# Cross-attention over gathered unmasked keys, then a quantized LoRA feed-forward layer

A Trainium2 kernel in raw Bass, and a series of changes to it. Each change is traced through the code, then its result is given.

The fast path walks 128 attention tiles, 16 slots for each of 8 batches, while the projections of the next batch and the output tail of earlier tiles are threaded between them. The Tensor engine issues score, projection and tail matmuls into PSUM; three banks, `p_item`, rotate over a numbered list of items, and `p_scores` holds two score tiles. The Scalar engine writes fp16 high halves and the exponentials, the Vector engine writes low halves, row maxima and normalised outputs, and the Pool engine splits the probabilities and finishes layer-norm statistics. SBUF buffers such as `lora`, `oT_hi` and `attn` are views into one arena handed out by `Layout`. Every order between engines is an explicit semaphore count, chiefly `item_made`, `item_hi`, `item_done`, `scored`, `max_made` and `exp_made`.

## The inputs

The reference program's inputs, by name, type and shape:

~~~text
x: float32 [8, 512, 256]
ctx_1024: float32 [8, 1024, 256]
mask_1x1xSxS2_bk1: bool [1, 1, 512, 1024]
L0_xattn_w_q: float32 [256, 1024]
L0_xattn_w_k: float32 [256, 1024]
L0_xattn_w_v: float32 [256, 1024]
L0_xattn_w_o: float32 [1024, 256]
L0_ffn_kernel: float32 [256, 256]
L0_ffn_bias: float32 [256]
L0_ffn_a: float32 [256, 16]
L0_ffn_b: float32 [16, 256]
~~~

## The kernel

This version passes the check below. Parts that the changes do not touch are left out, as marked.

~~~python
import concourse.bass as bass
from concourse import mybir
from contextlib import ExitStack
fp32 = mybir.dt.float32
fp16 = mybir.dt.float16
i32 = mybir.dt.int32
u8 = mybir.dt.uint8
ALU = mybir.AluOpType
ACT = mybir.ActivationFunctionType
AX = mybir.AxisListType
P = 128
EPS = 1e-5
QMAX = 7.0
ROUND = 1.5 * 2.0 ** 23
LOWEST = -3.0e38
MASKED = -1.0e30
WINDOW = 160
REST = WINDOW - P
GROUP = P // REST
WS = 64.0
def xattn_ffn(nc, x, ctx_in, mask, w_q, w_k, w_v, w_o, kern, bias, lora_a, lora_b, out):
    B, S, D = x.shape
    K = ctx_in.shape[1]
    HD = w_q.shape[1]
    DH = 64
    H = HD // DH
    R = lora_a.shape[1]
    ST, KT, DT, HT = S // P, K // P, D // P, HD // P
    NG = H // GROUP
    PV_BEHIND, HALF_BUFS, TURN_BUFS = 3, 3, 4
    SCALE = DH ** -0.5
    F_EXP = SCALE / (WS * WS)
# ... lines 33 to 40 left out
    with es:
        def sb(name, shape, dt=fp32):
            return es.enter_context(nc.sbuf_tensor(name, shape, dt))
        def sem(name):
            return es.enter_context(nc.semaphore(name))
# ... lines 46 to 63 left out
        ARENA = 186 * 1024
# ... lines 65 to 68 left out
            def take(self, shape, dt=fp32):
                n = 1
                for s in shape:
                    n *= s
                words = n if dt in (fp32, i32) else n // 2
                a = arena[:, self.at:self.at + words]
                self.at += words
                assert self.at * 4 <= ARENA, self.at * 4
                if dt != fp32:
                    a = a.bitcast(dt)
                names = [f"a{i}" for i in range(len(shape))]
                if len(shape) == 1:
                    return a
                return a.rearrange(f"p ({' '.join(names)}) -> p {' '.join(names)}",
                                   **{m: s for m, s in zip(names[1:], shape[1:])})
# ... lines 84 to 139 left out
        vs_lo = f.take([H, DH + 1], fp16)
        an = Layout()
        an.at = f.at
        mask_h = an.take([ST, K], fp16)
        key_no = an.take([K], fp16)
# ... lines 145 to 149 left out
        pT = [f.take([3, GROUP, P], fp16) for _ in range(TURN_BUFS)]
        neg_max = [f.take([GROUP]) for _ in range(2)]
        inv_sum = [f.take([GROUP]) for _ in range(2)]
        f_raw.at = f.at
        raw_w = [raw_q, raw_k, raw_v, f_raw.take([DT * HD])]
        attn = [f.take([HD]) for _ in range(2)]
        lora_at = Layout()
        lora_at.at = f.at
        lora = lora_at.take([DT, D])
        oT_hi = f.take([HT, P], fp16)
        oT_lo = f.take([HT, P], fp16)
        x1 = f.take([D])
        x1b = [f.take([D]) for _ in range(2)]
        x2 = f.take([D])
        x2T_hi = f.take([DT, P], fp16)
# ... lines 165 to 173 left out
        t_stats = f.take([6])
        t_mv = f.take([2])
        t_var = f.take([1])
        t_minus = f.take([1])
        t_rstd = f.take([1])
        t_shift = f.take([1])
        MIXED, FIRST, END, START, T0, T1, T2, SLOT, HEAD = 0, 1, 2, 3, 4, 5, 6, 8, 10
        KEEP, REST_KEEP, REST_ROW, LEAD, SHORT = 11, 12, 13, 14, 15
        ps_a = es.enter_context(nc.psum_tensor("ps_a", [P, 2, 1024], fp32))
        gp_s = ps_a
        ps_b = [es.enter_context(nc.psum_tensor(f"ps_b{i}", [P, 512], fp32)) for i in range(4)]
        gp_t = ps_b[0:2]
        gp_o, gp_w = ps_b[2], ps_b[3]
        p_scores = [ps_a[:, i, :].rearrange("p (i n) -> p i n", i=2) for i in range(2)]
        p_max = [p_scores[i][:, 0, 2 * WINDOW:2 * WINDOW + GROUP] for i in range(2)]
        p_out = ps_b[0]
        p_lora, p_bias = ps_b[0], ps_a[:, 1, 512:1024]
        p_item = ps_b[1:4]
        p_max_row, p_max_all = ps_a[0:1, 1, 0:P], ps_a[:, 1, 256:257]
        ident_made = sem("ident_made")
        consts_made = sem("consts_made")
        w_loaded = sem("w_loaded")
        ffn_loaded = sem("ffn_loaded")
        mask_loaded = sem("mask_loaded")
        mask_cast = sem("mask_cast")
# ... lines 199 to 279 left out
        ITEMS = []
# ... lines 281 to 293 left out
        NI = len(ITEMS)
        assert NI % 2 == 0
        NU = ST * H
        TAIL = 5
        def item_evacuation(eng, kind, i, j, src, copy, scale_copy):
# ... lines 299 to 304 left out
            if kind == "k":
                return copy(g_kT[:, i, j * 512:(j + 1) * 512], src[:, :])
            n = 512 // DH
            return copy(g_v[:, i, j * n:(j + 1) * n, 0:DH], src[:, :].rearrange("p (h d) -> p h d", h=n))
        NS = ST * NG
        NT = B * ST
        LAST = B * NS
        SLOTS = LAST + 3 * NG
        LANES = 3
        QUADS = B // GROUP
        PROJ = [["c", "x0"], [], ["x1"], ["k0", "k1"],
                ["k2", "k3"], [], ["q0"], ["q1"],
                ["q2", "q3"], [], ["q4"], ["q5"],
                ["q6", "q7"], [], ["v0"], ["v1"]]
        QUAD_ITEMS = {5: "h", 7: "r0", 11: "r1"}
        FIRST_PROJ = [["c", "x0"], ["x1"], ["k0", "k1"], ["k2"],
                      ["k3", "q0"], ["q1"], ["q2"], ["q3", "q4"],
                      ["q5"], [], ["q6"], ["q7", "v0"],
                      ["v1"], [], [], []]
        DEEP = 4
        LATE = [[("n", 3)], [("w", 2)], [("f", 3), ("o0", 1)], [("o1", 1)]]
        K_TILES = 2
        AHEAD = ["x0", "x1"] + [f"q{i}" for i in range(6)]
        ALL_PROJ = AHEAD + ["h", "c", "q6", "k0", "q7", "k1", "k2", "k3", "v0", "v1", "r0", "r1"]
        SPLIT = ("o0", "o1", "n")
        def slot_items(k):
            proj = list((FIRST_PROJ if k < NS else PROJ)[k % NS]) if k < LAST - NS else []
            if k % (NS * GROUP) // NS == 2 and k < LAST - GROUP * NS and k % NS in QUAD_ITEMS:
                proj.append(QUAD_ITEMS[k % NS])
            late = [(name, k // NG - back) for name, back in LATE[k % NG] if 0 <= k // NG - back < NT]
            return proj, late
        items_at, hi_at = [len(ALL_PROJ)], [len(ALL_PROJ)]
        for k in range(SLOTS):
            proj, late = slot_items(k)
            assert len(proj) + len(late) <= LANES
            items_at.append(items_at[k] + len(proj) + len(late))
            hi_at.append(hi_at[k] + len(proj) + sum(name in SPLIT for name, _ in late))
        class Slot:
            def __init__(self, k):
                self.k = k
                self.u, self.batch, self.par = k % NS, k // NS, k // NS % 2
                self.t, self.g = self.u // NG, self.u % NG
                self.proj, self.late = slot_items(k)
                self.norm_ahead = k < LAST - 2 * NS
            def before(self):
                return Slot(self.k - 1)
            def bank(self, i):
                return (items_at[self.k] + i) % LANES
            def item(self, i, more=0):
                return items_at[self.k] + i + more
            def hi_item(self, i, more=0):
                return hi_at[self.k] + i + more
        class Start:
            k, batch, par, proj = -1, -1, 1, ALL_PROJ
            def item(self, i, more=0):
                return i + more
            hi_item = item
            def bank(self, i):
                return i % LANES
        W_ORDER = (0, 1, 2, 3)
        def split_low(eng, i):
            eng.wait_ge(scaled, W_ORDER.index(i) + 1)
            eng.tensor_tensor(w_lo[i], raw_w[i], w_hi[i], ALU.subtract).then_inc(split_lo[i], 1)
        def split_query_low(eng, part):
            def cols(w):
                return w.rearrange("p (t n) -> p t n", t=DT)[:, :, part * HD // 2:(part + 1) * HD // 2]
            eng.wait_ge(scaled, 1)
            eng.tensor_tensor(cols(w_lo[0]), cols(raw_w[0]), cols(w_hi[0]), ALU.subtract).then_inc(split_lo[0], 1)
        def ffn_grid(dve):
            def link(ins, done):
                ins.then_inc(ffn_steps, 1)
                dve.wait_ge(ffn_steps, done)
# ... lines 377 to 380 left out
        def ffn_weights(dve):
            def link(ins, done):
                ins.then_inc(ffn_steps, 1)
                dve.wait_ge(ffn_steps, done)
            link(nc.vector.tensor_scalar(ffn_w[:, :, :], ffn_t[:, :, :], ROUND, QMAX, ALU.subtract, ALU.min), 4)
            link(nc.vector.tensor_scalar(ffn_t[:, :, :], ffn_w[:, :, :], -8.0, ffn_scale[:, 2:3], ALU.max, ALU.mult), 5)
            dve.wait_ge(lora_copied, 1)
            nc.vector.tensor_tensor(ffn_w[:, :, :], ffn_t[:, :, :], lora, ALU.add).then_inc(ffn_made, 1)
        def rest_ready(batch):
            quad = batch // GROUP
            if quad == 0:
                return ALL_PROJ.index("h") + 1
            k = (quad * GROUP - 2) * NS + next(u for u in QUAD_ITEMS if QUAD_ITEMS[u] == "h")
            return items_at[k] + slot_items(k)[0].index("h") + 1
        def values_ready(batch):
            quad = batch // GROUP
            if quad == 0:
                return ALL_PROJ.index("r1") + 1
            k = (quad * GROUP - 2) * NS + next(u for u in QUAD_ITEMS if QUAD_ITEMS[u] == "r1")
            return items_at[k] + slot_items(k)[0].index("r1") + 1
        def fast_sp(sp):
            def turn_probs(k):
                sp.wait_ge(p_lo_made, k + 1)
                if k >= TURN_BUFS:
                    sp.wait_ge(pv_made, k - TURN_BUFS + 1)
                sp.dma_start_transpose(
                    pT[k % TURN_BUFS].rearrange("p i h q -> p (i h) q"),
                    p_half[k % HALF_BUFS].rearrange("p i h q -> p (i h q)")).then_inc(turned[k % TURN_BUFS], 16)
            def rest_values(batch):
                sp.wait_ge(item_done, values_ready(batch))
                if batch >= 2:
                    sp.wait_ge(pv_made, (batch - 1) * NS)
                rows = slice(REST * (batch % GROUP), REST * (batch % GROUP + 1))
                for i, src in enumerate((vs_hi, vs_lo, vs_hi)):
                    sp.dma_start(vr[batch % 2][REST * i:REST * (i + 1)], src[rows]).then_inc(vr_loaded[batch % 2], 16)
            def slot(s):
                if s.k < LAST:
                    turn_probs(s.k)
                if s.k == 0:
                    sp.wait_ge(keep_made, 1)
                    sp.wait_ge(zeros_made, 5)
                    rest_values(0)
                if s.u == 4 and s.batch + 1 < B:
                    rest_values(s.batch + 1)
                if s.u == (4 if s.batch == 0 else 1) and s.norm_ahead:
                    sp.wait_ge(xn_made, ST * (s.batch + 2))
                    sp.dma_start(x_in, x_v[s.batch + 2]).then_inc(x_loaded, 16)
                tile = s.k // NG - 1
                if s.g == 2 and 0 <= tile < NT:
                    if tile >= 2:
                        sp.wait_ge(t_var_made, tile - 1)
                    sp.dma_start(x_res[:, tile % 2], xt_v[tile]).then_inc(res_loaded[tile % 2], 16)
                tile = s.k // NG - 3
                if s.g == 3 and 0 <= tile:
                    sp.wait_ge(out_made, tile + 1)
                    sp.dma_start(outt_v[tile], y[:, tile % 2]).then_inc(out_stored[tile % 2], 16)
            for k in range(SLOTS):
                slot(Slot(k))
            for i in range(2):
                sp.wait_ge(out_stored[i], 16 * (NT // 2 + 1))
        def gather(b):
                nc.gpsimd.indirect_dma_start(
# ... lines 443 to 450 left out
        def fast_pool(pool):
            def norm(n):
                pool.wait_ge(ln_var_made, n)
                nc.gpsimd.tensor_tensor(ln_rstd, ln_var, neg_half[:, :], ALU.pow).then_inc(ln_pow_made, 1)
                pool.wait_ge(ln_pow_made, n - 1)
                nc.gpsimd.tensor_tensor(ln_shift, ln_minus, ln_rstd, ALU.mult).then_inc(ln_rstd_made, 1)
            def rest_parts(i):
                return p_half[i][:, 2].rearrange("p e (c k) -> p e c k", c=P // REST)
            def split_probs(k):
                pool.wait_ge(exp_made, k + 1)
                if k >= HALF_BUFS:
                    old = k - HALF_BUFS
                    pool.wait_ge(turned[old % TURN_BUFS], 16 * (old // TURN_BUFS + 1))
                main, rest = probs[k % 2][:, :, 0:P], probs[k % 2][:, :, P:WINDOW]
                hi_main, lo_main = p_half[k % HALF_BUFS][:, 0], p_half[k % HALF_BUFS][:, 1]
                rests = rest_parts(k % HALF_BUFS)
                nc.gpsimd.tensor_copy(hi_main, main).then_inc(p_hi_made, 1)
                nc.gpsimd.tensor_copy(rests[:, :, 0:2, :], rest.unsqueeze(2).broadcast_to([P, GROUP, 2, REST])) \
                    .then_inc(p_hi_made, 1)
                pool.wait_ge(p_hi_made, 2 * k + 1)
                nc.gpsimd.tensor_tensor(lo_main, main, hi_main, ALU.subtract)
                pool.wait_ge(p_hi_made, 2 * k + 2)
                nc.gpsimd.tensor_tensor(rests[:, :, 2, :], rest, rests[:, :, 0, :], ALU.subtract).then_inc(p_lo_made, 1)
            gather(1)
            for i in range(HALF_BUFS):
                nc.gpsimd.memset(rest_parts(i)[:, :, 3, :], 0.0)
            split_low(nc.gpsimd, 3)
            norm(2)
            def slot(s):
                if s.k < LAST - 1:
                    split_probs(s.k)
                if s.k == LAST - 2:
                    split_probs(LAST - 1)
                tile = s.k // NG - 2
                if s.g == 2 and 0 <= tile < NT:
                    pool.wait_ge(t_var_made, tile + 1)
                    nc.gpsimd.tensor_tensor(t_rstd, t_var, neg_half[:, 0:1], ALU.pow).then_inc(t_pow_made, 1)
                    pool.wait_ge(t_pow_made, tile + 1)
                    nc.gpsimd.tensor_tensor(t_shift, t_minus, t_rstd, ALU.mult).then_inc(t_rstd_made, 1)
                    nc.gpsimd.tensor_tensor(x1b[tile % 2], x1, bias_all[:, :], ALU.add).then_inc(x1b_made, 1)
                if s.u == 1 and s.norm_ahead:
                    pool.wait_ge(item_made, ALL_PROJ.index("c") + 1 if s.batch == 0 else items_at[s.k - 1 - NS] + 1)
                    gather(s.batch + 2)
                if s.u == 2 and s.batch % GROUP == 1 and s.batch < B - GROUP:
                    pool.wait_ge(item_made, rest_ready(s.batch))
                    gather_rest(s.batch // GROUP + 1)
                if s.u == 11 and s.norm_ahead:
                    norm(s.batch + 3)
            for k in range(SLOTS):
# ... lines 500 to 503 left out
        def rescale(act, i):
            act.wait_ge(split_hi, W_ORDER.index(i) + 1)
            nc.scalar.activation(raw_w[i], raw_w[i], ACT.Copy, scale=WS).then_inc(scaled, 1)
        def fast_act(act):
            def item(s, i, name):
# ... lines 509 to 512 left out
                if kind == "c":
                    own = slice(REST * ((s.batch + 1) % GROUP), REST * ((s.batch + 1) % GROUP + 1))
                    ins = nc.scalar.activation(cT_hi[:, :, 0:P], bank[:, 0:D].rearrange("p (d k) -> p d k", d=DT),
                                               ACT.Copy)
                    act.wait_ge(item_done, rest_ready(s.batch + 1))
                    nc.scalar.activation(cT_hi[:, :, P:WINDOW], rT_hi[:, :, own], ACT.Copy)
                    ins = nc.scalar.activation(cT_lo[:, :, P:WINDOW], rT_lo[:, :, own], ACT.Copy)
# ... lines 520 to 543 left out
                ins.then_inc(item_hi, 1)
            def exps(k):
                act.wait_ge(max_made, k + 1)
                if k >= 2:
                    act.wait_ge(p_lo_made, k - 1)
                for h in range(GROUP):
                    ins = nc.scalar.activation(probs[k % 2][:, h, :],
                                               p_scores[k % 2][:, h % 2, h // 2 * WINDOW:(h // 2 + 1) * WINDOW],
                                               ACT.Exp, bias=neg_max[k % 2][:, h:h + 1], scale=F_EXP)
                ins.then_inc(exp_made, 1)
            def norm_apply(t, n):
                act.wait_ge(ln_rstd_made, n)
                nc.scalar.activation(xn[:, t, :], x_in[:, t, :], ACT.Identity, bias=ln_shift[:, t:t + 1],
                                     scale=ln_rstd[:, t:t + 1]).then_inc(xn_made, 1)
            def tail_item(s, i, name):
                act.wait_ge(item_made, s.item(i, 1))
                bank = p_item[s.bank(i)]
                if name == "n":
                    ins = nc.scalar.activation(x2T_hi.rearrange("p t q -> p (t q)"), bank[:, 0:D], ACT.Copy)
                else:
                    m = slice(HT // 2 * int(name[1]), HT // 2 * (int(name[1]) + 1))
                    ins = nc.scalar.activation(oT_hi[:, m, :].rearrange("p t q -> p (t q)"), bank[:, :], ACT.Copy)
                ins.then_inc(item_hi, 1)
            s = Start()
            for i, name in enumerate(ALL_PROJ):
                if i < len(AHEAD):
                    continue
                item(s, i, name)
                if name == "k0":
                    act.wait_ge(rows_made, 2)
                    for par in range(2):
                        nc.scalar.activation(v_hi[par][:, :, DH], ones_h[:, 0:H], ACT.Copy, scale=span[:, KEEP:KEEP + 1])
                    nc.scalar.activation(vs_hi[:, :, DH], ones_h[:, 0:H], ACT.Copy,
                                         scale=span[:, REST_KEEP:REST_KEEP + 1]).then_inc(keep_made, 1)
                if name == "k1":
                    exps(0)
                if name == "k3":
                    exps(1)
                if name in ("v1", "r1"):
                    half = int(name == "r1")
                    for t in range(ST // 2 * half, ST // 2 * (half + 1)):
                        norm_apply(t, 2)
                    exps(2 + half)
            def slot(s):
                for name, tile in s.late:
                    if name == "n":
                        act.wait_ge(t_rstd_made, tile + 1)
                        nc.scalar.activation(x2, x1, ACT.Identity, bias=t_shift[:, :], scale=t_rstd[:, :]) \
                            .then_inc(x2_made, 1)
                if DEEP - 1 <= s.k < LAST - 1:
                    exps(s.k + 1)
                if s.k == 4:
                    act.wait_ge(ffn_made, 1)
                    nc.scalar.activation(f_ffn_hi, ffn_w[:, :, :], ACT.Copy).then_inc(split_hi, 1)
                for i, name in enumerate(s.proj):
                    item(s, i, name)
                for i, (name, _) in enumerate(s.late):
                    if name in SPLIT:
                        tail_item(s, len(s.proj) + i, name)
                if s.norm_ahead and s.u >= NS - ST:
                    norm_apply(s.u - (NS - ST), s.batch + 3)
            for k in range(SLOTS):
                slot(Slot(k))
        def fast_dve(dve):
            links = [0]
            def link(ins):
                links[0] += 1
                ins.then_inc(f_chain, 1)
                dve.wait_ge(f_chain, links[0])
# ... lines 613 to 615 left out
            def norm_stats(t, n):
                dve.wait_ge(x_loaded, n)
                ins = nc.vector.bn_stats(ln_stats[:, t, :], x_in[:, t, :])
                if t == ST - 1:
                    link(ins)
            def norm_var():
                nc.vector.memset(wait_slot[:, :], 0.0)
                for t in range(ST):
                    ins = nc.vector.bn_aggr(ln_mv[:, t, :], ln_stats[:, t, :])
                link(ins)
                nc.vector.tensor_scalar(ln_minus, ln_mv[:, :, 0], -1.0, None, ALU.mult)
                nc.vector.tensor_scalar(ln_var, ln_mv[:, :, 1], EPS, None, ALU.add).then_inc(ln_var_made, 1)
            def item(s, i, name):
# ... lines 629 to 658 left out
                else:
                    ins = nc.vector.tensor_tensor(f_q[par][:, 1, j, :], bank[:, :], f_q[par][:, 0, j, :],
                                                  ALU.subtract)
                ins.then_inc(item_done, 1)
            def maxima(k):
                dve.wait_ge(scored, k + 1)
                link(nc.vector.tensor_reduce(
                    p_max[k % 2].rearrange("p (i e) -> p e i", e=2),
                    p_scores[k % 2][:, :, 0:2 * WINDOW].rearrange("p e (i k) -> p e i k", i=2), AX.X, ALU.max,
                    negate=True))
                nc.vector.tensor_scalar(neg_max[k % 2], p_max[k % 2], F_EXP, None, ALU.mult).then_inc(max_made, 1)
            for i, name in enumerate(ALL_PROJ):
                if i < len(AHEAD) - 2:
                    continue
                item(start, i, name)
                if name == "k1":
                    maxima(0)
                if name == "k2":
                    maxima(1)
                if name == "v0":
                    maxima(2)
                if name == "r0":
                    maxima(3)
                if name == "c":
                    for t in range(ST):
                        norm_stats(t, 32)
                if name == "k0":
                    norm_var()
            def tail_item(s, i, name, tile):
                bank = p_item[s.bank(i)]
                if name in SPLIT:
                    split_before = sum(other in SPLIT for other, _ in s.late[:i - len(s.proj)])
                    dve.wait_ge(item_hi, s.hi_item(len(s.proj) + split_before, 1))
                else:
                    dve.wait_ge(item_made, s.item(i, 1))
                if name[0] == "o":
                    m = slice(HT // 2 * int(name[1]), HT // 2 * (int(name[1]) + 1))
                    nc.vector.tensor_tensor(oT_lo[:, m, :].rearrange("p t q -> p (t q)"), bank[:, :],
                                            oT_hi[:, m, :].rearrange("p t q -> p (t q)"), ALU.subtract) \
                        .then_inc(item_done, 1)
                elif name == "n":
                    nc.vector.tensor_tensor(x2T_lo.rearrange("p t q -> p (t q)"), bank[:, 0:D],
                                            x2T_hi.rearrange("p t q -> p (t q)"), ALU.subtract).then_inc(item_done, 1)
                elif name == "w":
                    dve.wait_ge(res_loaded[tile % 2], 16 * (tile // 2 + 1))
                    if tile >= 1:
                        dve.wait_ge(x1b_made, tile)
                    nc.vector.scalar_tensor_tensor(out=x1, in0=bank[:, 0:D], scalar=1.0 / (WS * WS),
                                                   in1=x_res[:, tile % 2], op0=ALU.mult, op1=ALU.add) \
                        .then_inc(item_done, 1)
                    dve.wait_ge(item_done, s.item(i, 1))
                    link(nc.vector.bn_stats(t_stats, x1))
                    nc.vector.memset(wait_slot[:, :], 0.0)
                    link(nc.vector.bn_aggr(t_mv, t_stats))
                    nc.vector.tensor_scalar(t_minus, t_mv[:, 0:1], -1.0, None, ALU.mult)
                    nc.vector.tensor_scalar(t_var, t_mv[:, 1:2], EPS, None, ALU.add).then_inc(t_var_made, 1)
                else:
                    dve.wait_ge(x1b_made, tile + 1)
                    dve.wait_ge(out_stored[tile % 2], 16 * (tile // 2 + 1))
                    nc.vector.tensor_tensor(y[:, tile % 2], bank[:, 0:D], x1b[tile % 2], ALU.add).then_inc(out_made, 1)
                    dve.wait_ge(out_made, tile + 1)
                    dve.sem_inc(item_done, 1)
            def slot(s):
                k = s.k - PV_BEHIND - 1
                if 0 <= k < LAST:
                    out_bank = p_out[:, 0:GROUP * (DH + 1)].rearrange("p (h d) -> p h d", h=GROUP)
                    dve.wait_ge(pv_made, k + 1)
                    link(nc.vector.reciprocal(inv_sum[k % 2], out_bank[:, :, DH]))
                    nc.vector.tensor_tensor(
                        attn[k // NG % 2][:, k % NG * GROUP * DH:(k % NG + 1) * GROUP * DH]
                        .rearrange("p (h d) -> p h d", h=GROUP),
                        out_bank[:, :, 0:DH], inv_sum[k % 2].unsqueeze(2).broadcast_to([P, GROUP, DH]), ALU.mult) \
                        .then_inc(attn_made, 1)
                b = s.before() if s.k >= 1 else None
                first = 1
                if b:
                    for i, name in enumerate(b.proj[:first]):
                        item(b, i, name)
                if DEEP - 1 <= s.k < LAST - 1:
                    maxima(s.k + 1)
                if s.k == 1:
                    ffn_grid(dve)
                if s.k == 3:
                    ffn_weights(dve)
                if s.k == 5:
                    dve.wait_ge(split_hi, 5)
                    nc.vector.tensor_tensor(f_ffn_lo, ffn_w[:, :, :], f_ffn_hi, ALU.subtract).then_inc(ffn_split, 1)
                if b:
                    for i, name in enumerate(b.proj[first:]):
                        item(b, first + i, name)
                    for i, (name, tile) in enumerate(b.late):
                        tail_item(b, len(b.proj) + i, name, tile)
                if s.norm_ahead and s.u in (9, 10):
                    for t in range(ST // 2 * (s.u - 9), ST // 2 * (s.u - 8)):
                        norm_stats(t, 16 * (s.batch + 3))
                if s.norm_ahead and s.u == 11:
                    norm_var()
            for k in range(SLOTS):
                slot(Slot(k))
        def fast_pe(pe):
            def wt(i, half):
                return (w_hi, w_lo)[half][i].rearrange("p (t n) -> p t n", t=HT if i == 3 else DT)
            def halves(dst, terms, first=True, last=True):
                n = 3 * len(terms)
                for j, (a_hi, a_lo, b_hi, b_lo) in enumerate(terms):
# ... lines 764 to 767 left out
            def claim(s, i):
                if s.k >= 0 or i >= LANES:
                    pe.wait_ge(item_done, s.item(i, 1 - LANES))
                return p_item[s.bank(i)]
            def item(s, i, name):
                kind, j = name[0], int(name[1:] or 0)
                bank = claim(s, i)
                if kind == "c":
                    b = s.batch + 1
                    pe.wait_ge(gathered[b % 2], 16 * (b // 2 + 1))
                    for d in range(DT):
                        mm = nc.tensor.transpose(bank[:, d * P:(d + 1) * P], c_in[b % 2][:, d * P:(d + 1) * P],
                                                 ident[:, :])
                elif kind == "h":
                    pe.wait_ge(rest_gathered, 16 * ((s.batch + 2) // GROUP + 1))
                    for d in range(DT):
                        mm = nc.tensor.transpose(bank[:, d * P:(d + 1) * P], c_rest[:, d * P:(d + 1) * P], ident[:, :])
                elif kind == "x":
                    pe.wait_ge(xn_made, ST * (s.batch + 2))
                    for t in range(ST):
                        mm = nc.tensor.transpose(bank[:, t * P:(t + 1) * P], xn[:, t, j * P:(j + 1) * P], ident[:, :])
                elif kind == "k":
                    a, z = K_TILES * j, K_TILES * (j + 1)
                    for m in range(a, z):
                        cols = slice(m * P, (m + 1) * P)
                        mm = halves(bank[:, (m - a) * WINDOW:(m - a + 1) * WINDOW],
                                    [(wt(1, 0)[:, d, cols], wt(1, 1)[:, d, cols], cT_hi[:, d, :],
                                      cT_lo[:, d, :]) for d in range(DT)])
                elif kind == "q":
                    cols = slice(j * P, (j + 1) * P)
                    mm = halves(bank[:, :], [(wt(0, 0)[:, d, cols], wt(0, 1)[:, d, cols], xT_hi[:, d, :],
                                              xT_lo[:, d, :]) for d in range(DT)])
                else:
                    high, low = (cT_hi, cT_lo) if kind == "v" else (rT_hi, rT_lo)
                    cols = slice(j * 512, (j + 1) * 512)
                    mm = halves(bank[:, :], [(high[:, d, 0:P], low[:, d, 0:P], wt(2, 0)[:, d, cols],
                                              wt(2, 1)[:, d, cols]) for d in range(DT)])
                mm.then_inc(item_made, 1)
            def queries_done(batch, grp):
# ... lines 807 to 810 left out
                return Slot(k).item(slot_items(k)[0].index(last), 1)
            def scores(k):
                par, t, grp = k // NS % 2, k % NS // NG, k % NG
                if t == 0:
                    pe.wait_ge(item_done, queries_done(k // NS, grp))
                if k >= 2:
                    pe.wait_ge(exp_made, k - 1)
                elif k == 1:
                    pe.wait_ge(bias_copied, 1)
                    pe.wait_ge(ffn_max_all, 1)
                for i in range(2):
                    m = 2 * grp + i
                    for q_half, k_half in ((0, 0), (0, 1), (1, 0)):
                        for e in range(2):
                            own = slice(e * DH, (e + 1) * DH)
                            mm = nc.tensor.matmul(p_scores[k % 2][:, e, i * WINDOW:(i + 1) * WINDOW],
                                                  f_q[par][own, q_half, m, t * P:(t + 1) * P],
                                                  f_k[par][own, k_half, m, :],
                                                  start=(q_half + k_half == 0), stop=(q_half == 1))
                mm.then_inc(scored, 1)
            def weighted_values(k):
                par, grp = k // NS % 2, k % NG
                pe.wait_ge(turned[k % TURN_BUFS], 16 * (k // TURN_BUFS + 1))
                if k == 0:
                    pe.wait_ge(lora_copied, 1)
                if k % NS == 0:
                    pe.wait_ge(vr_loaded[par], 16 * 3 * (k // NS // 2 + 1))
                if k >= 1:
                    pe.wait_ge(attn_made, k)
                turn, cols = pT[k % TURN_BUFS], DH + 1
                for e in range(GROUP):
                    h, dst = grp * GROUP + e, p_out[:, e * cols:(e + 1) * cols]
                    halves(dst, [(turn[:, 0, e, :], turn[:, 1, e, :], v_hi[par][:, h, :], v_lo[par][:, h, :])],
                           last=False)
                    mm = nc.tensor.matmul(dst, turn[:, 2, e, :], vr[par][:, h, :], start=False, stop=True)
                mm.then_inc(pv_made, 1)
            start = Start()
            for i, name in enumerate(ALL_PROJ):
                if i < len(AHEAD):
                    continue
                if name in ("k0", "v0"):
                    pe.wait_ge(split_lo[{"k0": 1, "v0": 2}[name]], 1)
                if name == "k0":
                    pe.wait_ge(item_done, ALL_PROJ.index("c") + 1)
                item(start, i, name)
                if name == "k1":
                    scores(0)
                if name == "k2":
                    scores(1)
                if name == "v0":
                    scores(2)
                if name == "r0":
                    scores(3)
            pe.wait_ge(keep_made, 1)
            pe.wait_ge(zeros_made, 5)
            def tail_item(s, i, name, tile):
                bank = claim(s, i)
                if name[0] == "o":
                    pe.wait_ge(attn_made, NG * tile + (2 if name == "o0" else 4))
                    for m in range(HT // 2):
                        c = int(name[1]) * HT // 2 + m
                        mm = nc.tensor.transpose(bank[:, m * P:(m + 1) * P],
                                                 attn[tile % 2][:, c * P:(c + 1) * P], ident[:, :])
                elif name == "w":
                    if tile == 0:
                        pe.wait_ge(split_lo[3], 1)
                    pe.wait_ge(item_done, items_at[s.k - 1])
                    mm = halves(bank[:, 0:D], [(oT_hi[:, m, :], oT_lo[:, m, :], wt(3, 0)[:, m, :],
                                                wt(3, 1)[:, m, :]) for m in range(HT)])
                elif name == "n":
                    pe.wait_ge(x2_made, tile + 1)
                    for d in range(DT):
                        mm = nc.tensor.transpose(bank[:, d * P:(d + 1) * P], x2[:, d * P:(d + 1) * P], ident[:, :])
                else:
                    if tile == 0:
                        pe.wait_ge(ffn_split, 1)
                    pe.wait_ge(item_done, items_at[s.k - 1])
                    mm = halves(bank[:, 0:D], [(x2T_hi[:, d, :], x2T_lo[:, d, :], f_ffn_hi[:, d, :],
                                                f_ffn_lo[:, d, :]) for d in range(DT)])
                mm.then_inc(item_made, 1)
            def slot(s):
                if DEEP - 2 <= s.k < LAST - 2:
                    scores(s.k + 2)
                if 0 <= s.k - PV_BEHIND < LAST:
                    weighted_values(s.k - PV_BEHIND)
                for i, name in enumerate(s.proj):
                    item(s, i, name)
                for i, (name, tile) in enumerate(s.late):
                    tail_item(s, len(s.proj) + i, name, tile)
            for k in range(SLOTS):
                slot(Slot(k))
        def after_setup(eng):
            for i in range(4):
                eng.wait_ge(raw_loaded[i], 16)
            eng.wait_ge(x_loaded, 32)
            eng.wait_ge(scaled, 3)
            eng.wait_ge(split_lo[0], 2)
            eng.wait_ge(split_lo[1], 1)
            eng.wait_ge(split_lo[2], 1)
            eng.wait_ge(zeros_made, 5)
            eng.wait_ge(gathered[0], 16)
            eng.wait_ge(rest_gathered, 16)
            eng.wait_ge(item_hi, len(AHEAD))
            eng.wait_ge(lora_copied, 1)
            eng.wait_ge(bias_copied, 1)
# ... lines 916 to 961 left out
        def general_dve(dve):
# ... lines 963 to 974 left out
            LINKS = ST + 1 + NU + ST * 2
# ... lines 976 to 978 left out
                def link(ins, apart=False):
                    chain[0] += 1
                    ins.then_inc(g_dve, 1)
                    dve.wait_ge(g_dve, base + chain[0])
                    if apart:
                        nc.vector.memset(wait_slot[:, :], 0.0)
# ... lines 985 to 1054 left out
        def general_pe(pe):
# ... lines 1056 to 1065 left out
            with pe.Fori(0, B) as b:
                for n, (kind, i, j) in enumerate(ITEMS):
                    dst = gp_t[n % 2]
                    pe.wait_ge(g_item_dve if n % 2 == 0 else g_item_act, b * (NI // 2) + (n // 2 + 1))
                    if kind == "xT":
                        for t in range(ST):
# ... lines 1072 to 1096 left out
                pe.wait_ge(g_item_act, b * (NI // 2) + (NI // 2 + 1))
                def scores(u):
                    t, h = u // H, u % H
                    lo = DH * (h % 2)
                    for c in range(K // 512):
                        mm = nc.tensor.matmul(gp_s[:, u % 2, c * 512:(c + 1) * 512],
                                              g_qT[lo:lo + DH, h // 2, t * P:(t + 1) * P],
                                              g_kT[lo:lo + DH, h // 2, c * 512:(c + 1) * 512], start=True, stop=True)
                    mm.then_inc(g_scores, 1)
# ... lines 1106 to 1205 left out
        def _(act):
# ... lines 1207 to 1213 left out
            def query_high(j):
                i = ALL_PROJ.index(f"q{j}")
                act.wait_ge(item_made, i + 1)
                nc.scalar.activation(f_q[0][:, 0, j, :], p_item[i % LANES][:, :], ACT.Copy).then_inc(item_hi, 1)
            act.wait_ge(consts_made, 7)
            nc.scalar.activation(key_end, key_no, ACT.Copy, scale=-0.125)
# ... lines 1220 to 1224 left out
            for j in range(DT):
                act.wait_ge(item_made, j + 1)
                nc.scalar.activation(xT_hi[:, j, :], p_item[j][:, :], ACT.Copy).then_inc(item_hi, 1)
            high(act, 1)
            rescale(act, 1)
            high(act, 2)
            act.wait_ge(split_lo[0], 1)
            query_high(0)
            rescale(act, 2)
# ... lines 1234 to 1240 left out
            act.wait_ge(lora_made, 1)
            nc.scalar.activation(lora.rearrange("p t n -> p (t n)"), p_lora[:, :], ACT.Copy).then_inc(lora_copied, 1)
            query_high(4)
            query_high(5)
            path(act, fast_act, general_act)
        @block.vector
        def _(dve):
            steps = [0]
            def link(ins):
                steps[0] += 1
                ins.then_inc(setup_dve, 1)
                dve.wait_ge(setup_dve, steps[0])
# ... lines 1253 to 1278 left out
            def query_low(j):
                i = ALL_PROJ.index(f"q{j}")
                dve.wait_ge(item_hi, i + 1)
                nc.vector.tensor_tensor(f_q[0][:, 1, j, :], p_item[i % LANES][:, :], f_q[0][:, 0, j, :],
                                        ALU.subtract).then_inc(item_done, 1)
            def row_numbers(j):
                link(nc.vector.scalar_tensor_tensor(out=scratch, in0=key_no, scalar=col(SLOT + j), in1=ps_a[:, 0, :],
# ... lines 1286 to 1298 left out
            for j in range(DT):
                dve.wait_ge(item_hi, j + 1)
                nc.vector.tensor_tensor(xT_lo[:, j, :], p_item[j][:, :], xT_hi[:, j, :], ALU.subtract) \
                    .then_inc(item_done, 1)
            row_numbers(0)
            nc.vector.tensor_scalar(key_rows[:, :, 0], batch_row[:, :, 0], col(T1), None, ALU.add).then_inc(rows_made, 1)
            link(nc.vector.tensor_scalar(key_left, ps_a[:, 0, :], S - 0.5, None, ALU.is_lt))
            link(nc.vector.tensor_scalar(col(SHORT), col(LEAD), float(K) - 0.5, None, ALU.is_lt))
            dve.wait_ge(split_lo[0], 2)
            query_low(0)
            row_numbers(1)
# ... lines 1310 to 1330 left out
        def _(pe):
# ... lines 1332 to 1356 left out
            def query(j):
                i = ALL_PROJ.index(f"q{j}")
                if i >= LANES:
                    pe.wait_ge(item_done, max(i + 1 - LANES, DT))
                pe.wait_ge(split_lo[0], 1 + j // (HT // 2))
                cols = slice(j * P, (j + 1) * P)
                for d in range(DT):
# ... lines 1364 to 1366 left out
                mm.then_inc(item_made, 1)
            pe.wait_ge(item_done, DT)
            query(0)
            pe.wait_ge(ffn_max_part, 1)
# ... lines 1371 to 1377 left out
_INS = ['x', 'ctx_1024', 'mask_1x1xSxS2_bk1', 'L0_xattn_w_q', 'L0_xattn_w_k', 'L0_xattn_w_v', 'L0_xattn_w_o',
        'L0_ffn_kernel', 'L0_ffn_bias', 'L0_ffn_a', 'L0_ffn_b']
_OUTS = [((8, 512, 256), 'float32')]
def kernel(**inputs):
# ... lines 1382 to 1387 left out
    for name in _INS:
        a = _np.ascontiguousarray(inputs[name])
        arrays[f"in_{name}_dram"] = a
        args.append(nc.dram_tensor(f"in_{name}_dram", a.shape, _mybir.dt.from_np(a.dtype), kind="ExternalInput").ap())
    for i, (shape, dtype) in enumerate(_OUTS):
        dt = _mybir.dt.from_np(_np.dtype(dtype))
        args.append(nc.dram_tensor(f"out_{i}_dram", shape, dt, kind="ExternalOutput").ap())
# ... lines 1395 to 1399 left out
~~~

## The check

Each version is built for the chip and then run in the instruction-level simulator with its race detector on. The run must end, and the outputs must be finite and agree with the reference within bounds. A version can fail by a data race (a PSUM bank conflict among them), a semaphore race, a deadlock, NaN or inf, wrong values, a read of memory that it has not written, or a refusal by the build. The simulator fills memory that was never written with NaN and refuses most reads of bytes that still belong to an earlier tile.

## Change 1, to the kernel above

~~~diff
--- before.py
+++ after.py
@@ -153,9 +153,6 @@
         f_raw.at = f.at
         raw_w = [raw_q, raw_k, raw_v, f_raw.take([DT * HD])]
         attn = [f.take([HD]) for _ in range(2)]
-        lora_at = Layout()
-        lora_at.at = f.at
-        lora = lora_at.take([DT, D])
         oT_hi = f.take([HT, P], fp16)
         oT_lo = f.take([HT, P], fp16)
         x1 = f.take([D])
@@ -177,6 +174,7 @@
         t_minus = f.take([1])
         t_rstd = f.take([1])
         t_shift = f.take([1])
+        lora = f.take([DT, D])
         MIXED, FIRST, END, START, T0, T1, T2, SLOT, HEAD = 0, 1, 2, 3, 4, 5, 6, 8, 10
         KEEP, REST_KEEP, REST_ROW, LEAD, SHORT = 11, 12, 13, 14, 15
         ps_a = es.enter_context(nc.psum_tensor("ps_a", [P, 2, 1024], fp32))
@@ -317,15 +315,17 @@
                 ["q2", "q3"], [], ["q4"], ["q5"],
                 ["q6", "q7"], [], ["v0"], ["v1"]]
         QUAD_ITEMS = {5: "h", 7: "r0", 11: "r1"}
-        FIRST_PROJ = [["c", "x0"], ["x1"], ["k0", "k1"], ["k2"],
-                      ["k3", "q0"], ["q1"], ["q2"], ["q3", "q4"],
-                      ["q5"], [], ["q6"], ["q7", "v0"],
-                      ["v1"], [], [], []]
+        FIRST_PROJ = [["c"], ["k0", "k1"], ["k2", "k3"], ["x0", "x1"],
+                      ["q0"], ["q1"], ["q2"], ["q3"],
+                      ["q4", "q5"], [], ["q6"], ["q7"],
+                      ["v0"], ["v1"], [], []]
         DEEP = 4
         LATE = [[("n", 3)], [("w", 2)], [("f", 3), ("o0", 1)], [("o1", 1)]]
         K_TILES = 2
         AHEAD = ["x0", "x1"] + [f"q{i}" for i in range(6)]
-        ALL_PROJ = AHEAD + ["h", "c", "q6", "k0", "q7", "k1", "k2", "k3", "v0", "v1", "r0", "r1"]
+        ALL_PROJ = AHEAD + ["h", "c", "k0", "q6", "k1", "q7", "k2", "k3", "r0", "r1", "v0", "v1"]
+        SCORES_BEHIND = {"q6": 0, "q7": 1, "k3": 2, "v0": 3}
+        NORM_SLOT = 0
         SPLIT = ("o0", "o1", "n")
         def slot_items(k):
             proj = list((FIRST_PROJ if k < NS else PROJ)[k % NS]) if k < LAST - NS else []
@@ -398,6 +398,9 @@
                 return ALL_PROJ.index("r1") + 1
             k = (quad * GROUP - 2) * NS + next(u for u in QUAD_ITEMS if QUAD_ITEMS[u] == "r1")
             return items_at[k] + slot_items(k)[0].index("r1") + 1
+        def first_item(name):
+            k = next(k for k in range(NS) if name in FIRST_PROJ[k])
+            return items_at[k] + FIRST_PROJ[k].index(name) + 1
         def fast_sp(sp):
             def turn_probs(k):
                 sp.wait_ge(p_lo_made, k + 1)
@@ -475,10 +478,11 @@
             for i in range(HALF_BUFS):
                 nc.gpsimd.memset(rest_parts(i)[:, :, 3, :], 0.0)
             split_low(nc.gpsimd, 3)
-            norm(2)
             def slot(s):
                 if s.k < LAST - 1:
                     split_probs(s.k)
+                if s.k == NORM_SLOT:
+                    norm(2)
                 if s.k == LAST - 2:
                     split_probs(LAST - 1)
                 tile = s.k // NG - 2
@@ -579,11 +583,14 @@
                     exps(0)
                 if name == "k3":
                     exps(1)
-                if name in ("v1", "r1"):
-                    half = int(name == "r1")
-                    for t in range(ST // 2 * half, ST // 2 * (half + 1)):
+                if name == "r1":
+                    exps(2)
+                if name == "v1":
+                    for t in range(ST // 2):
                         norm_apply(t, 2)
-                    exps(2 + half)
+                    exps(3)
+                    for t in range(ST // 2, ST):
+                        norm_apply(t, 2)
             def slot(s):
                 for name, tile in s.late:
                     if name == "n":
@@ -592,7 +599,7 @@
                             .then_inc(x2_made, 1)
                 if DEEP - 1 <= s.k < LAST - 1:
                     exps(s.k + 1)
-                if s.k == 4:
+                if s.k == 9:
                     act.wait_ge(ffn_made, 1)
                     nc.scalar.activation(f_ffn_hi, ffn_w[:, :, :], ACT.Copy).then_inc(split_hi, 1)
                 for i, name in enumerate(s.proj):
@@ -671,18 +678,12 @@
                 if i < len(AHEAD) - 2:
                     continue
                 item(start, i, name)
-                if name == "k1":
-                    maxima(0)
-                if name == "k2":
-                    maxima(1)
-                if name == "v0":
-                    maxima(2)
-                if name == "r0":
-                    maxima(3)
-                if name == "c":
+                if name in SCORES_BEHIND:
+                    maxima(SCORES_BEHIND[name])
+                if name == "q7":
                     for t in range(ST):
                         norm_stats(t, 32)
-                if name == "k0":
+                if name == "k2":
                     norm_var()
             def tail_item(s, i, name, tile):
                 bank = p_item[s.bank(i)]
@@ -736,11 +737,11 @@
                         item(b, i, name)
                 if DEEP - 1 <= s.k < LAST - 1:
                     maxima(s.k + 1)
-                if s.k == 1:
+                if s.k == 6:
                     ffn_grid(dve)
-                if s.k == 3:
+                if s.k == 8:
                     ffn_weights(dve)
-                if s.k == 5:
+                if s.k == 10:
                     dve.wait_ge(split_hi, 5)
                     nc.vector.tensor_tensor(f_ffn_lo, ffn_w[:, :, :], f_ffn_hi, ALU.subtract).then_inc(ffn_split, 1)
                 if b:
@@ -848,19 +849,13 @@
             for i, name in enumerate(ALL_PROJ):
                 if i < len(AHEAD):
                     continue
-                if name in ("k0", "v0"):
-                    pe.wait_ge(split_lo[{"k0": 1, "v0": 2}[name]], 1)
+                if name in ("k0", "r0"):
+                    pe.wait_ge(split_lo[{"k0": 1, "r0": 2}[name]], 1)
                 if name == "k0":
                     pe.wait_ge(item_done, ALL_PROJ.index("c") + 1)
                 item(start, i, name)
-                if name == "k1":
-                    scores(0)
-                if name == "k2":
-                    scores(1)
-                if name == "v0":
-                    scores(2)
-                if name == "r0":
-                    scores(3)
+                if name in SCORES_BEHIND:
+                    scores(SCORES_BEHIND[name])
             pe.wait_ge(keep_made, 1)
             pe.wait_ge(zeros_made, 5)
             def tail_item(s, i, name, tile):
@@ -894,6 +889,8 @@
                 if 0 <= s.k - PV_BEHIND < LAST:
                     weighted_values(s.k - PV_BEHIND)
                 for i, name in enumerate(s.proj):
+                    if s.k < NS and name in ("k0", "q0"):
+                        pe.wait_ge(item_done, first_item("c" if name == "k0" else "x1"))
                     item(s, i, name)
                 for i, (name, tile) in enumerate(s.late):
                     tail_item(s, len(s.proj) + i, name, tile)
~~~

The change gives `lora` its own arena space, reorders `ALL_PROJ` and `FIRST_PROJ`, moves the early score, norm and exponential hooks to match, and delays the FFN weight steps. Two things are to be checked: whether `scores`, `maxima`, `exps` and `norm(2)` keep one tile order without a cycle of waits, and whether the `first_item` waits cover every `cT` and `xT` half that `k0` and `q0` read.

Past `AHEAD` the names run h, c, k0, q6, k1, q7, k2, k3, r0, r1, v0, v1. `SCORES_BEHIND` drives both `scores` and `maxima`, tiles 0 to 3 behind q6, q7, k3 and v0; the Scalar engine runs `exps(0)` to `exps(3)` after k1, k3, r1 and v1. `scores(2)` awaits `exp_made` 1 and `scores(3)` awaits 2, fed by maxima behind q6 and q7. `exps(3)` awaits `max_made` 4, raised behind v0, whose high half precedes it. `norm(2)` follows `split_probs(0)`, which needs `exp_made` 1, and its `norm_var` sits behind k2. The delayed FFN steps fall in Vector slots 6 and 8, Scalar slot 9 and Vector slot 10, ahead of the first f item in slot 14, and `lora` no longer shares words with `oT_hi`. Each wait names earlier work, so no cycle forms.

Startup fills items 0 to 19, so c is item 20, k0 21, x0 and x1 25 and 26, and q0 27. `claim` alone asks `item_done` 19 for k0 and 25 for q0. `first_item` asks 21 and 27, which counts c and both x items as closed by `ins.then_inc(item_done, 1)`. Later k and q items queue behind those waits, so the reads are covered.

Verdict: it passes the check.

Result: the version passed the check.

## Change 2, to the kernel above

~~~diff
--- before.py
+++ after.py
@@ -189,6 +189,7 @@
         p_out = ps_b[0]
         p_lora, p_bias = ps_b[0], ps_a[:, 1, 512:1024]
         p_item = ps_b[1:4]
+        p_last = ps_a[:, 0, 0:D]
         p_max_row, p_max_all = ps_a[0:1, 1, 0:P], ps_a[:, 1, 256:257]
         ident_made = sem("ident_made")
         consts_made = sem("consts_made")
@@ -323,6 +324,9 @@
                       ["v1"], [], [], []]
         DEEP = 4
         LATE = [[("n", 3)], [("w", 2)], [("f", 3), ("o0", 1)], [("o1", 1)]]
+        END_LATE = {LAST + 1: [("w", NT - 2), ("o0", NT - 1)], LAST + 2: [("f", NT - 3)], LAST + 3: [("o1", NT - 1)],
+                    LAST + 4: [("w", NT - 1)], LAST + 5: [("n", NT - 2)], LAST + 7: [("f", NT - 2), ("n", NT - 1)],
+                    LAST + 9: [("f", NT - 1)]}
         K_TILES = 2
         AHEAD = ["x0", "x1"] + [f"q{i}" for i in range(6)]
         ALL_PROJ = AHEAD + ["h", "c", "q6", "k0", "q7", "k1", "k2", "k3", "v0", "v1", "r0", "r1"]
@@ -332,7 +336,7 @@
             if k % (NS * GROUP) // NS == 2 and k < LAST - GROUP * NS and k % NS in QUAD_ITEMS:
                 proj.append(QUAD_ITEMS[k % NS])
             late = [(name, k // NG - back) for name, back in LATE[k % NG] if 0 <= k // NG - back < NT]
-            return proj, late
+            return proj, END_LATE.get(k, []) if k > LAST else late
         items_at, hi_at = [len(ALL_PROJ)], [len(ALL_PROJ)]
         for k in range(SLOTS):
             proj, late = slot_items(k)
@@ -354,6 +358,9 @@
                 return items_at[self.k] + i + more
             def hi_item(self, i, more=0):
                 return hi_at[self.k] + i + more
+        def end_item(name, tile):
+            k = next(k for k in END_LATE if (name, tile) in END_LATE[k])
+            return items_at[k] + END_LATE[k].index((name, tile)) + 1
         class Start:
             k, batch, par, proj = -1, -1, 1, ALL_PROJ
             def item(self, i, more=0):
@@ -685,7 +692,7 @@
                 if name == "k0":
                     norm_var()
             def tail_item(s, i, name, tile):
-                bank = p_item[s.bank(i)]
+                bank = p_last if (name, tile) == ("w", NT - 1) else p_item[s.bank(i)]
                 if name in SPLIT:
                     split_before = sum(other in SPLIT for other, _ in s.late[:i - len(s.proj)])
                     dve.wait_ge(item_hi, s.hi_item(len(s.proj) + split_before, 1))
@@ -701,6 +708,8 @@
                                             x2T_hi.rearrange("p t q -> p (t q)"), ALU.subtract).then_inc(item_done, 1)
                 elif name == "w":
                     dve.wait_ge(res_loaded[tile % 2], 16 * (tile // 2 + 1))
+                    if tile == NT - 1:
+                        dve.wait_ge(x2_made, tile)
                     if tile >= 1:
                         dve.wait_ge(x1b_made, tile)
                     nc.vector.scalar_tensor_tensor(out=x1, in0=bank[:, 0:D], scalar=1.0 / (WS * WS),
@@ -718,9 +727,7 @@
                     nc.vector.tensor_tensor(y[:, tile % 2], bank[:, 0:D], x1b[tile % 2], ALU.add).then_inc(out_made, 1)
                     dve.wait_ge(out_made, tile + 1)
                     dve.sem_inc(item_done, 1)
-            def slot(s):
-                k = s.k - PV_BEHIND - 1
-                if 0 <= k < LAST:
+            def normalise(k):
                     out_bank = p_out[:, 0:GROUP * (DH + 1)].rearrange("p (h d) -> p h d", h=GROUP)
                     dve.wait_ge(pv_made, k + 1)
                     link(nc.vector.reciprocal(inv_sum[k % 2], out_bank[:, :, DH]))
@@ -729,6 +736,9 @@
                         .rearrange("p (h d) -> p h d", h=GROUP),
                         out_bank[:, :, 0:DH], inv_sum[k % 2].unsqueeze(2).broadcast_to([P, GROUP, DH]), ALU.mult) \
                         .then_inc(attn_made, 1)
+            def slot(s):
+                if 0 <= s.k - PV_BEHIND - 1 < LAST - 1:
+                    normalise(s.k - PV_BEHIND - 1)
                 b = s.before() if s.k >= 1 else None
                 first = 1
                 if b:
@@ -747,6 +757,8 @@
                     for i, name in enumerate(b.proj[first:]):
                         item(b, first + i, name)
                     for i, (name, tile) in enumerate(b.late):
+                        if (name, tile) == ("o0", NT - 1):
+                            normalise(LAST - 1)
                         tail_item(b, len(b.proj) + i, name, tile)
                 if s.norm_ahead and s.u in (9, 10):
                     for t in range(ST // 2 * (s.u - 9), ST // 2 * (s.u - 8)):
@@ -889,8 +901,9 @@
                                                 f_ffn_lo[:, d, :]) for d in range(DT)])
                 mm.then_inc(item_made, 1)
             def slot(s):
-                if DEEP - 2 <= s.k < LAST - 2:
+                if DEEP - 2 <= s.k < LAST - 2 and s.k % 2 == 0:
                     scores(s.k + 2)
+                    scores(s.k + 3)
                 if 0 <= s.k - PV_BEHIND < LAST:
                     weighted_values(s.k - PV_BEHIND)
                 for i, name in enumerate(s.proj):
~~~

The change schedules the closing tail items from `END_LATE`, issues `scores` in pairs on even slots, moves the last `normalise` one slot earlier, and names `p_last` for the final `w` item. Two things are to be checked: whether the Vector engine reads the final `w` from the PSUM region the matmuls write, and whether the `item_done` wait before that `w` covers the `oT_lo` half from `o1`.

For the final `w` the Tensor engine still runs `bank = claim(s, i)` and `mm = halves(bank[:, 0:D], ...)`, so the product lands in a `p_item` bank. The Vector engine reads `p_last`, which is `ps_a[:, 0, 0:D]`, last filled by `scores(126)`. That place fails: old scores would enter `x1`.

`END_LATE` puts o1 of the last tile in slot `LAST + 3`, alone, and `w` in `LAST + 4`. Let o1 be item N, so `items_at[LAST + 3]` is N and `w` is item N + 1. The wait `pe.wait_ge(item_done, items_at[s.k - 1])` asks for N, which counts items 0 to N - 1 and leaves o1 out. `claim` asks only N - 1. In the regular schedule a whole slot lies between o1 and `w`.

The o1 transposes raise `item_made`, and the Scalar engine then copies into `oT_hi[:, 4:8]` while the Tensor engine goes on into `w`. Its term m = 4 reads `oT_hi[:, 4, :]` with nothing ordering it after that copy; `oT_lo` is equally uncovered. This data race precedes the `p_last` read, which awaits the finished product.

Verdict: it fails with a data race.

Result: the version failed with a data race.

~~~text
RaceCondition: Single-core race (core 0)
READ(arena) without proper synchronization with prior op WRITE(arena) which is Activation instruction #844, but this READ is only synchronized with Activation instructions through #843.
Prior Instruction I-3504 : ACT Activation wait:S[item_made]>=297 out=[dt.float16@arena_set+74016:[[95232, 128], [1, 512]]] in=[dt.float32@ps_b3_set:[[512, 128], [1, 512]], 0, 1, 0] func=ActivationFunctionType.Copy  update:S[item_hi]++1
Current Instruction I-14597 :  PE Matmult out=[dt.float32@ps_b1_set:[[512, 128], [1, 256]]] in=[dt.float16@arena_set+23552:[[95232, 128], [1, 256]], dt.float16@arena_set+74016:[[95232, 128], [1, 128]]] start_tensor_calc=False stop_tensor_calc=False tile_size=(128, 128) tile_position=(0, 0) 
~~~

## Change 3, to the kernel above

~~~diff
--- before.py
+++ after.py
@@ -325,7 +325,9 @@
         LATE = [[("n", 3)], [("w", 2)], [("f", 3), ("o0", 1)], [("o1", 1)]]
         K_TILES = 2
         AHEAD = ["x0", "x1"] + [f"q{i}" for i in range(6)]
-        ALL_PROJ = AHEAD + ["h", "c", "q6", "k0", "q7", "k1", "k2", "k3", "v0", "v1", "r0", "r1"]
+        ALL_PROJ = AHEAD + ["h", "c", "k0", "q6", "k1", "q7", "k2", "k3", "r0", "r1", "v0", "v1"]
+        SCORES_BEHIND = {"q6": 0, "q7": 1, "k3": 2, "v0": 3}
+        NORM_SLOT = 0
         SPLIT = ("o0", "o1", "n")
         def slot_items(k):
             proj = list((FIRST_PROJ if k < NS else PROJ)[k % NS]) if k < LAST - NS else []
~~~

The change reorders the names in `ALL_PROJ`, putting `r0` and `r1` before `v0` and `v1`, and defines `SCORES_BEHIND` and `NORM_SLOT`. Two things are to be checked: whether the hooks keyed on item names run `scores`, `maxima` and `exps` in an order their semaphores can satisfy, and whether a wait on `split_lo[2]` precedes the first item that reads `w_lo[2]`.

The startup tail now runs k2, k3, r0, r1, v0, v1, while the hooks still test literal names. `scores(3)` and `maxima(3)` follow r0, and `scores(2)` and `maxima(2)` follow v0. On the Scalar engine r1 leads to `exps(3)`, which awaits `max_made` 4. The fourth increment is `maxima(2)`, behind the Vector engine's v0, which needs the high half from the Scalar engine's v0, queued behind `exps(3)`. That order is a circle.

`split_low` writes `w_lo[2]` and raises `split_lo[2]`. The Tensor engine's test `if name in ("k0", "v0"):` places the wait on that semaphore before v0. r0 takes the `else` branch of `item`, whose terms include `wt(2, 1)`, and that is `w_lo[2]`. r0 now stands two items before v0, and its `claim` counts `item_done`, which says nothing of the split.

So the r0 matmuls read `w_lo[2]` unordered with its write, a data race. It is met before the circle closes, because `exps(3)` comes only after r1, which the Tensor engine issues behind r0.

Verdict: it fails with a data race.

Result: the version failed with a data race.

~~~text
RaceCondition: Single-core race (core 0)
READ(arena) without proper synchronization with prior op WRITE(arena) which is Pool instruction #26, but this READ is only synchronized with Pool instructions through #24.
Prior Instruction I-746 :  PL TensorTensor wait:S[scaled]>=3 out=[dt.float16@arena_set+28672:[[95232, 128], [1, 2048]]] in=[dt.float32@arena_set+6144:[[47616, 128], [1, 2048]], dt.float16@arena_set+20480:[[95232, 128], [1, 2048]]] op=AluOpType.subtract  update:S[split_lo2]++1
Current Instruction I-8037 :  PE Matmult out=[dt.float32@ps_b2_set:[[512, 128], [1, 512]]] in=[dt.float16@arena_set+28672:[[95232, 128], [1, 512]], dt.float16@arena_set+42112:[[95232, 128], [1, 128]]] start_tensor_calc=False stop_tensor_calc=False tile_size=(128, 128) tile_position=(0, 0) 
Prior Instruction Traceback:
  File 
~~~

## Change 4, on top of change 1

~~~diff
--- before.py
+++ after.py
@@ -583,14 +583,11 @@
                     exps(0)
                 if name == "k3":
                     exps(1)
-                if name == "r1":
-                    exps(2)
-                if name == "v1":
-                    for t in range(ST // 2):
+                if name in ("v1", "r1"):
+                    half = int(name == "r1")
+                    for t in range(ST // 2 * half, ST // 2 * (half + 1)):
                         norm_apply(t, 2)
-                    exps(3)
-                    for t in range(ST // 2, ST):
-                        norm_apply(t, 2)
+                    exps(2 + half)
             def slot(s):
                 for name, tile in s.late:
                     if name == "n":
@@ -599,7 +596,7 @@
                             .then_inc(x2_made, 1)
                 if DEEP - 1 <= s.k < LAST - 1:
                     exps(s.k + 1)
-                if s.k == 9:
+                if s.k == 4:
                     act.wait_ge(ffn_made, 1)
                     nc.scalar.activation(f_ffn_hi, ffn_w[:, :, :], ACT.Copy).then_inc(split_hi, 1)
                 for i, name in enumerate(s.proj):
~~~

The change ties the Scalar engine's `norm_apply` halves and `exps(2)`, `exps(3)` to `v1` and `r1`, and moves the `f_ffn_hi` copy from slot 9 to slot 4. Two things are to be checked: whether `max_made` can reach the count each `exps` call awaits at its new place, and whether `ffn_made` can be raised while the Scalar engine waits in slot 4.

`ALL_PROJ` has r0, r1, v0, v1 as items 16 to 19, so the Scalar engine meets r1 first. There `half` is 1: it runs `norm_apply` for t = 2 and 3, which `norm(2)` in Pool slot 0 satisfies, and then `exps(3)`, which awaits `max_made` 4. `SCORES_BEHIND` has `maxima(3)` behind v0, so after `maxima(0)`, `maxima(1)` and `maxima(2)` the count is 3.

To reach `maxima(3)` the Vector engine must finish v0, item 18, whose low half needs the 19th `item_hi`. The Scalar engine raises that in its own v0, queued behind `exps(3)`. `exps(3)` waits for `maxima(3)`, `maxima(3)` for the Vector v0, and that for the Scalar v0 behind `exps(3)`: the circle is closed.

The slot 4 copy is a second fault. It awaits `ffn_made`, raised by `ffn_weights` in Vector slot 8, but Vector slot 5 first needs the q0 high half, which the Scalar engine writes after that wait in slot 4. Startup precedes slot 4, so the run deadlocks at `max_made`.

Verdict: it deadlocks.

Result: the version deadlocked.

~~~text
DeadlockException: Deadlock detected!
simulate(): machine quiescent with 21 timeline(s) still parked — deadlock:
  core 0 I-2175: parked on SemWait { wait: SyncWait { sync_type: semaphore, id: 180, ant_name: Some("max_made"), wait_mode: sem_ge_imm, wait_value: Some(4), wait_reg: None }, receive_overhead_ns: 4 }
  core 0 I-4255: parked on SemWait { wait: SyncWait { sync_type: semaphore, id: 177, ant_name: Some("item_hi"), wait_mode: sem_ge_imm, wait_value: Some(19), wait_reg: None }, receive_overhead_ns: 7 }
  core 0 I-4257: parked on DeviceAcquire { device: Engine { engine: DVE, component: WAIT_STAGE }, role: OTHER, parts: DeviceParts { mask: 65535, mode: 0 } }
  core 0 I-4259: parked on DeviceAcquire { device: Engine { engine: DVE, component: WAIT_STAGE }, role: OTHER, parts: DeviceParts { mask: 65535, mode: 0 } }
[cut]
~~~
